# A change to a kernel

A Trainium2 kernel in Tile. Each change is traced through the code before it is run; then its result is given, and at the end why.

## The inputs

From the reference program:

~~~python
kernel_name = 'mk_adaln_d1_jaxref_r4_555c22'
~~~

The reference program's inputs, by name, type and shape:

~~~text
L0_attn_x: float32 [4, 512, 512]
L0_attn_Wq: float32 [512, 2048]
L0_attn_bq: float32 [2048]
L0_attn_Wk: float32 [512, 2048]
L0_attn_bk: float32 [2048]
L0_attn_Wv: float32 [512, 2048]
L0_attn_bv: float32 [2048]
L0_attn_Wo: float32 [2048, 512]
L0_attn_bo: float32 [512]
L0_ffn_gate_weight: float32 [8, 512]
L0_ffn_w_gate: float32 [8, 352, 512]
L0_ffn_w_up: float32 [8, 352, 512]
L0_ffn_w_down: float32 [8, 512, 352]
L0_ffn_sw_gate: float32 [704, 512]
L0_ffn_sw_up: float32 [704, 512]
L0_ffn_sw_down: float32 [512, 704]
L0_c: float32 [4, 512]
L0_wmod: float32 [512, 3072]
~~~

## The kernel

This version passes the check below. Parts that the changes do not touch are left out, as marked.

~~~python
from contextlib import ExitStack
import concourse.bass as bass
import concourse.tile as tile
from concourse import mybir
from concourse._compat import with_exitstack
from concourse.masks import make_causal_mask, make_identity
F32 = mybir.dt.float32
AF = mybir.ActivationFunctionType
ALU = mybir.AluOpType
AX = mybir.AxisListType
PSUM = bass.MemoryType.PSUM
P = 128
B, S, D = 4, 512, 512
H, DH = 16, 128
NE, F, NSH = 8, 352, 2
NC = D // P
NTB = S // P
GH = 4
NG = H // GH
# ... lines 20 to 27 left out
TOPK = 2
# ... lines 29 to 35 left out
SA, CA, GA, SB, CB, GB = range(6)
# ... lines 37 to 55 left out
):
# ... lines 57 to 59 left out
    const = ctx.enter_context(tc.tile_pool(name="const", bufs=1))
    psum = ctx.enter_context(tc.tile_pool(name="psum", bufs=2, space=PSUM))
    small = ctx.enter_context(tc.tile_pool(name="small", bufs=4))
    work = ctx.enter_context(tc.tile_pool(name="work", bufs=2))
    banks = ExitStack()
    attention = True
    psum2 = banks.enter_context(tc.tile_pool(name="psum2", bufs=1, space=PSUM))
    def bank(tag, name):
        if tag in ("ps", "pt"):
            return psum.tile([P, 512], F32, tag=tag, name=name)
        bufs = {"w": 3, "po": 1}.get(tag) if attention else 2
        return psum2.tile([P, 512], F32, tag=tag, bufs=bufs, name=name)
# ... lines 72 to 77 left out
    before = const.tile([P, P], F32, name="before")
    nc.gpsimd.affine_select(
# ... lines 80 to 82 left out
        fill=0.0,
# ... lines 84 to 87 left out
    rank = const.tile([P, NE], F32, name="rank")
    slot0 = const.tile([P, NE], F32, name="slot0")
    full = const.tile([P, B * NTB], F32, name="full")
    ltri = const.tile([P, NE, NE], F32, name="ltri")
    tileno = const.tile([P, NT], F32, name="tileno")
    nc.gpsimd.memset(ltri, 0.0)
    for e in range(NE):
        nc.gpsimd.memset(rank[:, e : e + 1], float(NE - e))
# ... lines 96 to 103 left out
    dram = ctx.enter_context(tc.tile_pool(name="dram", bufs=1, space=bass.MemoryType.DRAM))
    xs = dram.tile([NROW, D], F32, name="xs")
    ys = dram.tile([NT * P, D], F32, name="ys")
    cT = const.tile([P, NC, B], F32, name="cT")
    nc.sync.dma_start(out=cT, in_=cond)
    bqT = const.tile([P, H], F32, name="bqT")
    bkT = const.tile([P, H], F32, name="bkT")
    bvT = const.tile([P, H], F32, name="bvT")
    gwT = const.tile([P, NC, NE], F32, name="gwT")
    mod = const.tile([P, 2, NC, B], F32, name="mod")
    hots = [const.tile([P, B * NTB, NE], F32, name=f"hots_{k}") for k in range(TOPK)]
    cw = [const.tile([P, B * NTB], F32, name=f"cw_{k}") for k in range(TOPK)]
    slots = [const.tile([P, B * NTB], I32, name=f"slots_{k}") for k in range(TOPK)]
# ... lines 117 to 133 stand in the diff
        )
        return wm
    def modulate(sec, wm):
        pm = bank("ps", f"pm_{sec}")[:B, :]
        for c in range(NC):
            nc.tensor.matmul(
                pm, lhsT=cs[:, c, :], rhs=wm[:, c, :], start=(c == 0), stop=(c == NC - 1)
            )
        row = work.tile([B, D], F32, tag="gy", name=f"row_{sec}")
        if sec in (CA, CB):
            nc.vector.tensor_scalar_add(row, pm, 1.0)
        elif sec in (SA, SB):
            nc.vector.tensor_copy(row, pm)
        else:
            sgn = work.tile([B, D], F32, tag="gy", name=f"sgn_{sec}")
            nc.vector.tensor_scalar(sgn, pm, 0.0, 2.0, op0=ALU.is_ge, op1=ALU.mult)
# ... lines 150 to 154 left out
        if sec in (SA, CA):
            pt = bank("pt", f"pmt_{sec}")
            for c in range(NC):
                nc.tensor.transpose(
                    pt[:, c * B : (c + 1) * B], row[:, c * P : (c + 1) * P], ident[:B, :B]
                )
            nc.vector.tensor_copy(
                mod[:, sec].rearrange("p c b -> p (c b)"), pt[:, : NC * B]
            )
        else:
            nc.sync.dma_start(out=mod_rows[sec], in_=row)
    def spread(dst, sec, b=None):
        if b is None:
            src = mod_rows[sec].unsqueeze(0).to_broadcast([P, B, D])
        else:
            src = mod_rows[sec, b : b + 1, :].to_broadcast([P, D])
        nc.sync.dma_start(out=dst, in_=src)
    right = ExitStack()
# ... lines 173 to 192 stand in the diff
                op1=ALU.mult,
            )
        return xh
    def turned_block(b, n, xh, c):
        pt = bank("pt", f"pln_{n}_{b}_{c}")
        for t in range(NTB):
            nc.tensor.transpose(
# ... lines 200 to 217 stand in the diff
            for k in range(2)
        ]
        spread(rows[0], CB, b)
        spread(rows[1], SB, b)
        for t in range(NTB):
            nc.vector.tensor_mul(xh[:, t, :], xh[:, t, :], rows[0])
            nc.gpsimd.tensor_add(xh[:, t, :], xh[:, t, :], rows[1])
    def bc(a):
        return a.unsqueeze(2).to_broadcast([P, NTB, NE])
    def route(b, xh):
        def t8(tag):
# ... lines 229 to 254 stand in the diff
        nc.vector.tensor_reduce(red, sc, AX.X, ALU.add)
        nc.vector.reciprocal(red, red)
        nc.vector.tensor_tensor(sc, sc, bc(red), ALU.mult)
        blks = slice(b * NTB, (b + 1) * NTB)
        def top(k):
            best, first = t1(f"m{k}"), t1(f"f{k}")
            hot = hots[k][:, blks, :]
            nc.vector.tensor_reduce(best, sc, AX.X, ALU.max)
            nc.vector.tensor_tensor(hot, sc, bc(best), ALU.is_equal)
            nc.vector.tensor_tensor(
                hot, hot, rank.unsqueeze(1).to_broadcast([P, NTB, NE]), ALU.mult
            )
            nc.vector.tensor_reduce(first, hot, AX.X, ALU.max)
            nc.vector.tensor_tensor(hot, hot, bc(first), ALU.is_equal)
            return best, hot
        m1, hot1 = top(0)
        nc.vector.scalar_tensor_tensor(
            sc, hot1, -2.0, sc, op0=ALU.mult, op1=ALU.add
        )
        m2, hot2 = top(1)
        den = t1("den")
        nc.vector.tensor_add(den, m1, m2)
        nc.vector.tensor_scalar_add(den, den, 1e-20)
        nc.vector.reciprocal(den, den)
        nc.vector.tensor_mul(cw[0][:, blks], m1, den)
        nc.vector.tensor_mul(cw[1][:, blks], m2, den)
        yield
        hit = t8("hit")
# ... lines 283 to 286 left out
        pr = bank("pt", f"prk_{b}")[:, : NTB * NE]
# ... lines 288 to 297 left out
        nc.vector.tensor_tensor(
            at[:, blks, :],
            pr.rearrange("p (t e) -> p t e", e=NE),
            slot0.unsqueeze(1).to_broadcast([P, NTB, NE]),
            ALU.add,
        )
        for k, hot in ((0, hot1), (1, hot2)):
            mine, slot = t8("mine"), t1("slot")
            nc.vector.tensor_mul(mine, hot, at[:, blks, :])
            nc.vector.tensor_reduce(slot, mine, AX.X, ALU.add)
# ... lines 308 to 320 left out
    def plan_tiles(shp):
# ... lines 322 to 329 left out
        count = t("count", NE)
# ... lines 331 to 337 left out
        upto = t("upto", NE, NE)
        nc.vector.tensor_tensor(upto, ltri, over(tiles, NE), ALU.mult)
        ends = t("ends", NE)
        nc.vector.tensor_reduce(ends, upto, AX.X, ALU.add)
        past = t("past", NT, NE)
        nc.vector.tensor_tensor(past, each(tileno, NE), over(ends, NT), ALU.is_ge)
        which = t("which", NT)
        nc.vector.tensor_reduce(which, past, AX.X, ALU.add)
        nc.vector.tensor_scalar_min(which, which, float(NE - 1))
        expert_of = t("expert_of", NT, dt=I32)
        nc.vector.tensor_copy(expert_of, which)
        step = t("step", NE)
        nc.vector.tensor_scalar(
            step, tiles, float(-P), float(CAP), op0=ALU.mult, op1=ALU.add
        )
        nc.vector.tensor_tensor(past, past, over(step, NT), ALU.mult)
        nc.vector.tensor_reduce(which, past, AX.X, ALU.add)
        nc.vector.scalar_tensor_tensor(
            which, tileno, float(P), which, op0=ALU.mult, op1=ALU.add
# ... lines 357 to 359 left out
        move = t("move", NE)
        nc.vector.tensor_sub(move, ends, tiles)
        nc.vector.scalar_tensor_tensor(
            move, move, float(P), slot0, op0=ALU.mult, op1=ALU.subtract
# ... lines 364 to 366 left out
        for k in range(TOPK):
            mine, row, found = t("mine", B * NTB, NE), t("row", B * NTB), t(f"rows{k}", B * NTB, dt=I32)
            nc.vector.tensor_mul(mine, hots[k], at)
            nc.vector.tensor_reduce(row, mine, AX.X, ALU.add)
            nc.vector.tensor_copy(found, row)
            rows.append(found)
# ... lines 373 to 379 left out
    def sums_of_b(eng, w):
        eng.tensor_sub(w[:, 4], w[:, 3], w[:, 1])
        eng.tensor_sub(w[:, 1], w[:, 1], w[:, 0])
        eng.tensor_sub(w[:, 5], w[:, 3], w[:, 1])
        eng.tensor_sub(w[:, 6], w[:, 5], w[:, 2])
    att = left.enter_context(tc.tile_pool(name="att", bufs=2))
    wts = right.enter_context(tc.tile_pool(name="wts", bufs=2, side="right"))
    def seven(name, n, mm, take):
        def product(k):
            w = bank("w", f"w{k}_{name}")[:, :n]
            mm(k - 1, w)
# ... lines 391 to 407 stand in the diff
    def load_wq(j):
        w = wts.tile([P, 7, 2, DH], F32, tag="wq", name="wq")
        nc.sync.dma_start(out=w[:, :4].rearrange("p q c n -> p (q c n)"), in_=wq[j])
        sums_of_a(nc.gpsimd, w)
        return w
    def load_wk(i):
        w = wts.tile([P, 7, 2, DH], F32, tag="wk", name="wk")
        nc.sync.dma_start(out=w[:, :4].rearrange("p q c n -> p (q c n)"), in_=wk[i])
        sums_of_a(nc.gpsimd, w)
        return w
    def load_wv(g):
        w = wts.tile([P, 7, 2, 2 * DH], F32, tag="wv", bufs=1, name="wv")
# ... lines 420 to 422 left out
    def load_wo(b, g):
        w = att.tile([P, 2, 7, HW], F32, tag="wo", bufs=1, name=f"wo_{b}_{g}")
        nc.sync.dma_start(
            out=w[:, :, :4, :].rearrange("p h q n -> p h (q n)"),
            in_=wo[g].rearrange("p (h q) -> p h q", h=2),
        )
        nc.gpsimd.tensor_mul(
            w[:, :, :4, :].rearrange("p h (k s) n -> p h k (s n)", k=2),
            w[:, :, :4, :].rearrange("p h (k s) n -> p h k (s n)", k=2),
            ga_bc[b].unsqueeze(1).unsqueeze(1).to_broadcast([P, 2, 2, D]),
        )
        sums_of_b(nc.gpsimd, w.rearrange("p h q n -> p q h n"))
        return w
    def project_q(b, j, w, qT):
        def mm(i, dst):
            sa, sb_ = PROD[i]
            for c in range(2):
                nc.tensor.matmul(
                    dst,
                    lhsT=w[:, sa, c, :],
                    rhs=h7[b][:, sb_, c, :],
                    start=c == 0,
                    stop=c == 1,
                )
# ... lines 447 to 458 stand in the diff
            {
                "p1": lambda o, p: nc.scalar.activation(o, p, AF.Identity, bias=bias),
                "u2": lambda o, p, u: nc.vector.tensor_add(o, p, u),
# ... lines 462 to 476 stand in the diff
                for c in range(2):
                    nc.tensor.matmul(
                        dst[:, q * HW : (q + 1) * HW],
                        lhsT=ws2[q][:, sa, c, :],
                        rhs=h7[b][:, sb_, c, :],
                        start=q == 0 and c == 0,
                        stop=q == 1 and c == 1,
                    )
        def out(r, s):
            return kT[:, :, r, s * HW : (s + 1) * HW]
        def by_pair(a):
            return a.rearrange("p (q n) -> p q n", q=2)
        def biased(o, p, biases, scale=1.0):
            for q in range(2):
                nc.scalar.activation(
                    o[:, q], p[:, q], AF.Identity, bias=biases[q], scale=scale
                )
        def add(o, p, u, scale=qscale):
            nc.vector.scalar_tensor_tensor(
                o, by_pair(p), scale, by_pair(u), op0=ALU.mult, op1=ALU.add
            )
# ... lines 498 to 512 stand in the diff
            {
                "p1": lambda o, p: biased(by_pair(o), by_pair(p), bias, qscale),
                "u2": lambda o, p, u: add(by_pair(o), p, u),
                "u3": u3,
                "p5": lambda o, p: nc.scalar.mul(o, p, qscale),
                "22": lambda p5, u3: nc.gpsimd.tensor_add(
# ... lines 519 to 529 stand in the diff
        def mm(k, dst):
            sa, sb_ = PROD[k]
            for t2 in range(2):
                for c in range(2):
                    nc.tensor.matmul(
                        dst[:, t2 * HW : (t2 + 1) * HW],
                        lhsT=h7[b][:, sb_, c, t2 * P : (t2 + 1) * P],
                        rhs=w[:, sa, c, :],
# ... lines 538 to 550 stand in the diff
            {
                "p1": lambda o, p: nc.scalar.copy(o, p),
                "u2": lambda o, p, u: nc.vector.tensor_add(o, p, u),
                "u3": lambda o, p, u: nc.vector.tensor_add(o, p, u),
                "p5": lambda o, p: nc.scalar.copy(o, p),
                "22": lambda p5, u3: nc.gpsimd.tensor_add(
# ... lines 557 to 564 stand in the diff
        def mm(k, dst):
            sa, sb_ = PROD[k]
            for t2 in range(2):
                for hp in range(2):
                    nc.tensor.matmul(
                        dst[:, t2 * HW : (t2 + 1) * HW],
                        lhsT=oSs[hp][:, sa, t2 * P : (t2 + 1) * P],
                        rhs=w[:, hp, sb_, :],
                        start=t2 == 0 and hp == 0,
                        stop=t2 == 1 and hp == 1,
                    )
        def into(r, s):
            return xres[b][:, 2 * r : 2 * r + 2, s * HW : (s + 1) * HW]
# ... lines 578 to 584 stand in the diff
            nc.vector.tensor_sub(into(1, 0), into(1, 0), halves(p))
            add(nc.gpsimd, 1, 0, u3)
# ... lines 587 to 593 stand in the diff
            {
                "p1": lambda o, p: nc.scalar.copy(o, p),
                "u2": lambda o, p, u: nc.vector.tensor_add(o, p, u),
                "u3": lambda o, p, u: nc.vector.tensor_add(o, p, u),
                "p5": lambda o, p: nc.scalar.copy(o, p),
                "22": lambda p5, u3: add(nc.gpsimd, 1, 1, p5, u3),
                "21": less,
                "11": first,
                "12": last,
            },
# ... lines 604 to 611 stand in the diff
            ps = bank("ps", f"ps_{name}_{i}")
            q0 = h * S + i * P
            nc.tensor.matmul(
                ps[:, :n],
                lhsT=qT[:, q0 : q0 + P],
                rhs=kT[:, u // 2, u % 2, :n],
                start=True,
                stop=True,
            )
# ... lines 621 to 638 stand in the diff
            pt = bank("pt", f"ppt_{name}_{js[0]}")
            at = 0
            for j in js:
                for i in range(j, NTB):
                    nc.tensor.transpose(
                        pt[:, at : at + P],
                        prob[:, QO[i] + j * P : QO[i] + (j + 1) * P],
                        ident,
# ... lines 647 to 661 stand in the diff
            )
        nc.scalar.activation(
            oS[:, u % 2 : 4 : 2, :],
            po.rearrange("p (s n) -> p s n", s=2),
            AF.Identity,
            bias=bvT[:, h : h + 1],
# ... lines 668 to 676 stand in the diff
    wq_t = [load_wq(0), load_wq(1)]
    wv_t = [load_wv(0)]
# ... lines 679 to 690 stand in the diff
        gbo = work.tile([P, D], F32, tag="gy", name=f"gbo_{b}")
        nc.gpsimd.tensor_mul(gbo, bo_bc, ga_bc[b])
# ... lines 693 to 776 stand in the diff
                        with_bias(0)
                        wos[0] = load_wo(0, 0)
                    if mods:
# ... lines 780 to 793 stand in the diff
                        out=xs[k * n * P : (k + 1) * n * P, :].rearrange(
                            "(p n) (c w) -> p (n c) w", p=P, w=P
                        ),
                        in_=nothing.unsqueeze(1).to_broadcast([P, n * NC, P]),
                    )
            if G == NGB - 1:
                right.close()
# ... lines 801 to 808 stand in the diff
    attention = False
    psum2 = banks.enter_context(tc.tile_pool(name="psum3", bufs=2, space=PSUM))
    gb_bc = moe.tile([P, B, D], F32, tag="gb_bc", bufs=1, name="gb_bc")
    sgu = ws.rearrange("p (w c f) -> p w c f", w=2, c=NC)
    sdn = moe.tile([P, len(SCH), D], F32, tag="sdn", bufs=1, name="sdn")
    def shared_hidden(b, k):
        f0, fn = SCH[k]
        pg = bank("pj", f"pga_{b}_{k}")
        pu = bank("ps", f"pup_{b}_{k}")
        for w, ps in enumerate((pg, pu)):
            for c in range(NC):
                nc.tensor.matmul(
                    ps[:fn, :],
                    lhsT=sgu[:, w, c, f0 : f0 + fn],
                    rhs=h2s[b][:, c, :],
                    start=(c == 0),
                    stop=(c == NC - 1),
                )
        sg = moe.tile([P, S], F32, tag="sg", name=f"sg_{b}_{k}")
        nc.scalar.activation(sg[:fn, :], pg[:fn, :], AF.Silu)
        hid = moe.tile([P, S], F32, tag="hid", bufs=len(SCH) + 1, name=f"hid_{b}_{k}")
        nc.vector.tensor_mul(hid[:fn, :], sg[:fn, :], pu[:fn, :])
        return hid
    def shared_down(b, hids):
        for t in range(NTB):
            pd = bank("po", f"pd_{b}_{t}")
            for k, (_, fn) in enumerate(SCH):
# ... lines 836 to 843 left out
            sy = work.tile([P, D], F32, tag="gy", name=f"sy_{bt}")
            nc.vector.tensor_mul(sy, pd, gb_bc[:, b, :])
            nc.gpsimd.tensor_add(xres[b][:, t, :], xres[b][:, t, :], sy)
            if b >= half:
                finish(bt)
    wgu = [moe.tile([P, EGU], F32, tag=f"wgu{j}", bufs=1, name=f"wgu{j}") for j in range(2)]
    wdn = [moe.tile([P, EW - EGU], F32, tag=f"wdn{j}", bufs=1, name=f"wdn{j}") for j in range(2)]
# ... lines 851 to 857 left out
    def load_in(i):
        expert[i] = e = nc.sync.value_load(
            expert_of[0:1, i : i + 1], min_val=0, max_val=NE - 1
# ... lines 861 to 878 left out
    def tile_in(i, xt):
        pt = bank("pt", f"pxt_{i}")
# ... lines 881 to 890 left out
        for k, ps in enumerate((pg, pu)):
# ... lines 892 to 905 left out
    def tile_turn(i, ht):
        pt = bank("pt", f"pht_{i}")
# ... lines 908 to 910 left out
        nc.vector.tensor_copy(
            hT_t[:, 0:2, :].rearrange("p k s -> p (k s)"), pt[:, : 2 * P]
        )
        nc.scalar.copy(hT_t[:96, 2, :], pt[:96, 2 * P : 3 * P])
        return hT_t
    def tile_down(i, hT_t):
        py = bank("po", f"pyt_{i}")
        for k, (_, fn) in enumerate(FCH):
            nc.tensor.matmul(
                py,
                lhsT=hT_t[:fn, k, :],
                rhs=wdn[i % 2][:fn, k * D : (k + 1) * D],
# ... lines 923 to 925 left out
        yt = moe.tile([P, D], F32, tag="yt", name=f"yt_{i}")
        nc.scalar.copy(yt, py)
# ... lines 928 to 930 left out
    half = B // 2
    def finish(bt):
        b, t = divmod(bt, NTB)
        nc.sync.dma_start(out=out[b, t * P : (t + 1) * P, :], in_=xres[b][:, t, :])
    y_sb = []
    def fetch(n, bt):
        if not y_sb:
            y_sb.append(work.tile([P, 2, TOPK, D], F32, tag="xh", bufs=1, name="y_sb"))
# ... lines 939 to 946 left out
    def combine(n, bt):
        b, t = divmod(bt, NTB)
        y1, y2 = (y_sb[0][:, n % 2, k, :] for k in range(TOPK))
        nc.vector.tensor_scalar_mul(y1, y1, cw[0][:, bt : bt + 1])
        nc.vector.scalar_tensor_tensor(
            y2, y2, cw[1][:, bt : bt + 1], y1, op0=ALU.mult, op1=ALU.add
        )
        nc.vector.tensor_mul(y2, y2, gb_bc[:, b, :])
        nc.gpsimd.tensor_add(xres[b][:, t, :], xres[b][:, t, :], y2)
        if b < half:
            finish(bt)
    with tc.manual_schedule(engines={ENG.PE, ENG.DVE, ENG.Activation, ENG.SP}):
        def load_h2(b):
            h2s[b] = moe.tile([P, NC, S], F32, tag="h2", bufs=2, name=f"h2s_{b}")
            nc.sync.dma_start(out=h2s[b].rearrange("p c s -> p (c s)"), in_=h2[b])
        load_h2(0)
        nc.sync.dma_start(
            out=sdn.rearrange("p k d -> p (k d)"), in_=wshr[:, 2 * NC * FS :]
# ... lines 965 to 971 stand in the diff
        first, rest = steps[: len(steps) // 2], steps[len(steps) // 2 :]
        hids = {b: [] for b in range(B)}
        def shared(b, k):
            hids[b].append(shared_hidden(b, k))
            if k == 0 and b % half > 0:
                shared_down(b - 1, hids.pop(b - 1))
        for n, step in enumerate(first):
            shared(*step)
            if n == 0:
                xh = normed(B - 1, 2)
                by_rows(B - 1, xh)
            elif n == 2:
# ... lines 984 to 995 stand in the diff
                load_down(1)
            elif n == 10:
                xts = {0: load_rows(0), 1: load_rows(1)}
        shared_down(half - 1, hids.pop(half - 1))
        turned = {0: tile_in(0, xts.pop(0))}
        flat, made = {}, {}
        for i in range(NT + 1):
            if i < NT:
                ht = tile_hidden(i, turned.pop(i))
# ... lines 1005 to 1007 left out
                if i + 1 < NT:
                    turned[i + 1] = tile_in(i + 1, xts.pop(i + 1))
            if i >= 1:
                yt = tile_down(i - 1, flat.pop(i - 1))
# ... lines 1012 to 1017 left out
        for n, step in enumerate(rest):
# ... lines 1019 to 1021 left out
            elif n <= len(order) // 2:
# ... lines 1023 to 1026 left out
            shared(*step)
        shared_down(B - 1, hids.pop(B - 1))
# ... lines 1029 to 1031 left out
def kernel(**inputs):
    import numpy as np
    import concourse.bacc as bacc
    from concourse.bass_utils import run_bass_kernel_spmd
    a = {k.removeprefix("L0_"): np.asarray(v) for k, v in inputs.items()}
    def per_head(v):
        return v.reshape(H, DH).T
# ... lines 1039 to 1044 left out
    def chunked(w):
        return w.T.reshape(NC, P, w.shape[0]).transpose(1, 0, 2)
# ... lines 1047 to 1091 left out
    for name, v in given.items():
        v = np.ascontiguousarray(v)
        arrays[f"in_{name}_dram"] = v
        args.append(
            nc.dram_tensor(
# ... lines 1097 to 1099 left out
    args.append(nc.dram_tensor("out_0_dram", (B, S, D), F32, kind="ExternalOutput").ap())
# ... lines 1101 to 1104 left out
~~~

## The check

Each version is built for the chip and then run in the instruction-level simulator with its race detector on. The run must end, and the outputs must be finite and agree with the reference within bounds. A version can fail by a data race, a semaphore race, a deadlock, NaN or inf, wrong values, a read of memory that it has not written, or a refusal by the build. The simulator fills memory that was never written with NaN and refuses most reads of bytes that still belong to an earlier tile. Tile gives a tile its slot at its first write; tiles of one tag take their slots in the order in which the code first writes them, while other ready work may be reordered; a deadlock over slots is found when the kernel is built.

## Change 1, to the kernel above

~~~diff
--- before.py
+++ after.py
@@ -117,17 +117,14 @@
     at = const.tile([P, B * NTB, NE], F32, name="at")
     seen = const.tile([P, B * NTB + 1, NE], F32, name="seen")
     nc.gpsimd.memset(seen[:, 0, :], 0.0)
-    xr = dram.tile([B // 2, P, NTB * D], F32, name="xr")
+    xr = dram.tile([B - 1, P, NTB * D], F32, name="xr")
     h2 = dram.tile([B, P, NC * S], F32, name="h2")
     xres = {}
-    def load_x(b):
-        xres[b] = work.tile([P, NTB, D], F32, tag="xres", name=f"xres_{b}")
-        nc.sync.dma_start(out=xres[b], in_=x[b].rearrange("(t p) d -> p t d", p=P))
     mod_rows = dram.tile([6, B, D], F32, name="mod_rows")
     cs = small.tile([P, NC, B], F32, tag="cs", bufs=1, name="cs")
     nc.scalar.activation(cs, cT, AF.Silu)
     def load_wmod(pool, tag, sec):
-        wm = pool.tile([P, NC, D], F32, tag=tag, bufs=3 if tag == "qT" else 1, name=f"wm_{sec}")
+        wm = pool.tile([P, NC, D], F32, tag=tag, bufs=2 if tag == "kT" else 1, name=f"wm_{sec}")
         nc.sync.dma_start(
             out=wm,
             in_=wmod[:, sec * D : (sec + 1) * D].rearrange("(c p) n -> p c n", p=P),
@@ -173,20 +170,24 @@
     left = ExitStack()
     h2s = {}
     def normed(b, n):
+        if n == 1:
+            src = xh = late["first"]
+        else:
+            src = xres[b]
+            xh = work.tile([P, NTB, D], F32, tag="xh", bufs=1, name=f"xh_{n}_{b}")
         mv = small.tile([P, NTB, 2], F32, tag="mv", name=f"mv_{n}_{b}")
         for t in range(NTB):
             st = small.tile([P, 6], F32, tag="st", name=f"st_{n}_{b}_{t}")
-            nc.vector.bn_stats(st, xres[b][:, t, :])
+            nc.vector.bn_stats(st, src[:, t, :])
             nc.vector.bn_aggr(mv[:, t, :], st)
         rstd = small.tile([P, NTB], F32, tag="rstd", name=f"rstd_{n}_{b}")
         nc.vector.tensor_scalar_add(rstd, mv[:, :, 1], EPS)
         nc.vector.reciprocal(rstd, rstd)
         nc.scalar.activation(rstd, rstd, AF.Sqrt)
-        xh = work.tile([P, NTB, D], F32, tag="xh", bufs=1, name=f"xh_{n}_{b}")
         for t in range(NTB):
             nc.vector.tensor_scalar(
                 xh[:, t, :],
-                xres[b][:, t, :],
+                src[:, t, :],
                 mv[:, t, 0:1],
                 rstd[:, t : t + 1],
                 op0=ALU.subtract,
@@ -200,18 +201,17 @@
                 pt[:, t * P : (t + 1) * P], xh[:, t, c * P : (c + 1) * P], ident
             )
         return pt
-    def turn(b, xh, dst):
-        for c in range(NC):
-            pt = turned_block(b, 1, xh, c)
-            kh, c2 = divmod(c, 2)
-            nc.vector.tensor_scalar(
-                dst[:, 2 * kh : 2 * kh + 2, c2, :],
-                pt.rearrange("p (s w) -> p s w", s=2),
-                mod[:, CA, c, b : b + 1],
-                mod[:, SA, c, b : b + 1],
-                op0=ALU.mult,
-                op1=ALU.add,
-            )
+    def turn(b, c, xh, dst):
+        pt = turned_block(b, 1, xh, c)
+        kh, c2 = divmod(c, 2)
+        nc.vector.tensor_scalar(
+            dst[:, 2 * kh : 2 * kh + 2, c2, :],
+            pt.rearrange("p (s w) -> p s w", s=2),
+            mod[:, CA, c, b : b + 1],
+            mod[:, SA, c, b : b + 1],
+            op0=ALU.mult,
+            op1=ALU.add,
+        )
     def by_rows(b, xh):
         rows = [
             work.tile([P, D], F32, tag=f"rows{k}", bufs=1, name=f"rows{k}_{b}")
@@ -229,26 +229,36 @@
             return small.tile([P, NTB, NE], F32, tag=tag, bufs=2, name=f"{tag}_{b}")
         def t1(tag):
             return small.tile([P, NTB], F32, tag=tag, bufs=2, name=f"{tag}_{b}")
-        pl = bank("ps", f"prt_{b}")[:, : NTB * NE].rearrange("p (t e) -> p t e", e=NE)
+        sc, red = t8("sc"), t1("red")
+        hTs = {}
+        def logits(c):
+            pl = bank("w" if attention else "po", f"prt_{b}_{c}")[:, : NTB * NE]
+            for t in range(NTB):
+                nc.tensor.matmul(
+                    pl[:, t * NE : (t + 1) * NE],
+                    lhsT=hTs[c][:, t * P : (t + 1) * P],
+                    rhs=gwT[:, c, :],
+                    start=(t == 0),
+                    stop=(t == NTB - 1),
+                )
+            pl = pl.rearrange("p (t e) -> p t e", e=NE)
+            if c == 0:
+                nc.vector.tensor_copy(sc, pl)
+            else:
+                nc.vector.tensor_add(sc, sc, pl)
         for c in range(NC):
             pt = turned_block(b, 2, xh, c)
             if b + 1 < B:
-                hT = work.tile([P, S], F32, tag="gy", name=f"hT_{b}_{c}")
+                hTs[c] = work.tile([P, S], F32, tag="gy", name=f"hT_{b}_{c}")
             else:
-                hT = h2s[b][:, c, :]
-            nc.scalar.copy(hT, pt)
+                hTs[c] = h2s[b][:, c, :]
+            nc.scalar.copy(hTs[c], pt)
             if b + 1 < B:
-                nc.sync.dma_start(out=h2[b, :, c * S : (c + 1) * S], in_=hT)
-            for t in range(NTB):
-                nc.tensor.matmul(
-                    pl[:, t, :],
-                    lhsT=hT[:, t * P : (t + 1) * P],
-                    rhs=gwT[:, c, :],
-                    start=(c == 0 and t == 0),
-                    stop=(c == NC - 1 and t == NTB - 1),
-                )
-        sc, red = t8("sc"), t1("red")
-        nc.vector.tensor_copy(sc, pl)
+                nc.sync.dma_start(out=h2[b, :, c * S : (c + 1) * S], in_=hTs[c])
+            if c > 0:
+                logits(c - 1)
+            yield
+        logits(NC - 1)
         nc.vector.tensor_reduce(red, sc, AX.X, ALU.max)
         nc.vector.tensor_tensor(sc, sc, bc(red), ALU.subtract)
         nc.scalar.activation(sc, sc, AF.Exp)
@@ -391,17 +401,30 @@
             return w
         def tmp(k):
             return att.tile(
-                [P, S], F32, tag=k, bufs=2 if k == "u4" else 1, name=f"{k}_{name}"
-            )[:, :n]
-        p1, u2, u3, p5 = (tmp(k) for k in ("p1", "u2", "u3", "p5"))
+                [P, n], F32, tag=f"{k}_{n}", bufs=1, name=f"{k}_{name}"
+            )
+        p1, u2, u3 = (tmp(k) for k in ("p1", "u2", "u3"))
+        p5 = tmp("p5") if "p5" in take else None
         take["p1"](p1, product(1))
+        yield
         take["u2"](u2, product(6), p1)
+        yield
         take["u3"](u3, product(7), u2)
-        take["p5"](p5, product(5))
-        take["22"](p5, u3)
+        yield
+        w5 = product(5)
+        if "p5" in take:
+            take["p5"](p5, w5)
+        take["22"](p5 if "p5" in take else w5, u3)
+        u4 = None
+        if "u4" in take:
+            u4 = tmp("u4")
+            take["u4"](u4, p5 if "p5" in take else w5, u2)
+        yield
         take["21"](product(4), u3)
+        yield
         take["11"](product(2), p1)
-        take["12"](product(3), p5, u2, tmp)
+        yield
+        take["12"](product(3), *((p5, u2) if u4 is None else (u4,)))
     sbk = const.tile([P, H], F32, name="sbk")
     dbk = const.tile([P, H // 2], F32, name="dbk")
     dbq = const.tile([P, H // 2], F32, name="dbq")
@@ -447,12 +470,8 @@
         tokens = qT.rearrange("p (t j) -> p t j", j=H)
         def out(r, s):
             return tokens[:, s * HW : (s + 1) * HW, j + r * (H // 2)]
-        def last(p, p5, u2, tmp):
-            u4 = tmp("u4")
-            nc.gpsimd.tensor_add(u4, p5, u2)
-            nc.vector.tensor_add(out(0, 1), p, u4)
         bias, d = bqT[:, j : j + 1], dbq[:, j : j + 1]
-        seven(
+        yield from seven(
             f"q_{b}_{j}",
             HW,
             mm,
@@ -462,15 +481,14 @@
                 "u3": lambda o, p, u: nc.vector.scalar_tensor_tensor(
                     o, p, d, u, op0=ALU.add, op1=ALU.add
                 ),
-                "p5": lambda o, p: nc.scalar.copy(o, p),
-                "22": lambda p5, u3: nc.gpsimd.tensor_add(out(1, 1), p5, u3),
+                "22": lambda p, u3: nc.vector.tensor_add(out(1, 1), p, u3),
+                "u4": lambda o, p, u2: nc.vector.tensor_add(o, p, u2),
                 "21": lambda p, u3: nc.vector.tensor_sub(out(1, 0), u3, p),
                 "11": lambda p, p1: nc.vector.tensor_add(out(0, 0), p, p1),
-                "12": last,
+                "12": lambda p, u4: nc.vector.tensor_add(out(0, 1), p, u4),
             },
         )
-    def project_k(b, g, ws2):
-        kT = att.tile([P, 2, 2, S], F32, tag="kT", bufs=1, name=f"kT_{b}_{g}")
+    def project_k(b, g, ws2, kT):
         def mm(k, dst):
             sa, sb_ = PROD[k]
             for q in range(2):
@@ -498,15 +516,11 @@
         i = g * 2
         bias = [sbk[:, 2 * k : 2 * k + 1] for k in (i, i + 1)]
         d = [dbk[:, k : k + 1] for k in (i, i + 1)]
-        def last(p, p5, u2, tmp):
-            u4 = tmp("u4")
-            nc.gpsimd.tensor_add(u4, p5, u2)
-            add(out(0, 1), p, u4)
         def u3(o, p, u):
-            ub = att.tile([P, S], F32, tag="u4", bufs=2, name=f"u4_{b}_{g}")
+            ub = att.tile([P, S], F32, tag="u4_512", bufs=1, name=f"ub_{b}_{g}")
             biased(by_pair(ub), by_pair(u), d)
             add(by_pair(o), p, ub)
-        seven(
+        yield from seven(
             f"k_{b}_{g}",
             S,
             mm,
@@ -519,11 +533,11 @@
                     out(1, 1), by_pair(p5), by_pair(u3)
                 ),
                 "21": lambda p, u3: add(out(1, 0), p, u3, -qscale),
+                "u4": lambda o, p5, u2: nc.gpsimd.tensor_add(o, p5, u2),
                 "11": lambda p, p1: add(out(0, 0), p, p1),
-                "12": last,
+                "12": lambda p, u4: add(out(0, 1), p, u4),
             },
         )
-        return kT
     def halves(a):
         return a.rearrange("p (t n) -> p t n", t=2)
     def project_v(b, g, w, v):
@@ -538,13 +552,9 @@
                         start=t2 == 0 and c == 0,
                         stop=t2 == 1 and c == 1,
                     )
-        def last(p, p5, u2, tmp):
-            u4 = tmp("u4")
-            nc.gpsimd.tensor_add(u4, p5, u2)
-            nc.vector.tensor_add(out(0, 1), halves(p), halves(u4))
         def out(r, s):
             return v[:, 2 * s : 2 * s + 2, r * HW : (r + 1) * HW]
-        seven(
+        yield from seven(
             f"v_{b}_{g}",
             S,
             mm,
@@ -557,8 +567,9 @@
                     out(1, 1), halves(p5), halves(u3)
                 ),
                 "21": lambda p, u3: nc.vector.tensor_sub(out(1, 0), halves(u3), halves(p)),
+                "u4": lambda o, p5, u2: nc.gpsimd.tensor_add(o, p5, u2),
                 "11": lambda p, p1: nc.vector.tensor_add(out(0, 0), halves(p), halves(p1)),
-                "12": last,
+                "12": lambda p, u4: nc.vector.tensor_add(out(0, 1), halves(p), halves(u4)),
             },
         )
     def project_out(b, g, oSs, w):
@@ -578,7 +589,7 @@
         def add(eng, r, s, *terms):
             for t in terms:
                 eng.tensor_add(into(r, s), into(r, s), halves(t))
-        def last(p, p5, u2, tmp):
+        def last(p, p5, u2):
             add(nc.vector, 0, 1, p)
             add(nc.gpsimd, 0, 1, p5, u2)
         def less(p, u3):
@@ -587,7 +598,7 @@
         def first(p, p1):
             add(nc.vector, 0, 0, p)
             add(nc.gpsimd, 0, 0, p1)
-        seven(
+        yield from seven(
             f"o_{b}_{g}",
             S,
             mm,
@@ -604,8 +615,7 @@
         )
     QO = [i * (i + 1) // 2 * P for i in range(NTB)]
     KO = [0, 512, 896, 1152]
-    def scores(name, u, h, qT, kT):
-        prob = att.tile([P, 10 * P], F32, tag="prob", name=f"prob_{name}")
+    def scores(name, u, h, qT, kT, prob):
         rsum = small.tile([P, NTB], F32, tag="rsum", name=f"rsum_{name}")
         for i in range(NTB):
             n = (i + 1) * P
@@ -621,18 +631,17 @@
             nc.vector.tensor_add(ps[:, n - P : n], ps[:, n - P : n], cmask)
             nmax = small.tile([P, 1], F32, tag="nmax", name=f"nmax_{name}_{i}")
             nc.vector.tensor_reduce(nmax, ps[:, :n], AX.X, ALU.max, negate=True)
+            blk = prob[:, QO[i] : QO[i] + n]
             nc.scalar.activation(
-                prob[:, QO[i] : QO[i] + n],
-                ps[:, :n],
-                AF.Exp,
-                bias=nmax,
-                accum_out=rsum[:, i : i + 1],
-            )
-        nc.vector.reciprocal(rsum, rsum)
-        for i in range(NTB):
-            blk = prob[:, QO[i] : QO[i] + (i + 1) * P]
-            nc.vector.tensor_scalar_mul(blk, blk, rsum[:, i : i + 1])
-        return prob
+                blk, ps[:, :n], AF.Exp, bias=nmax, accum_out=rsum[:, i : i + 1]
+            )
+            if i + 1 == NTB:
+                nc.vector.reciprocal(rsum, rsum)
+                for k in range(NTB):
+                    blk = prob[:, QO[k] : QO[k] + (k + 1) * P]
+                    nc.scalar.mul(blk, blk, rsum[:, k : k + 1])
+            else:
+                yield
     def attend(name, u, h, prob, v, oS):
         probT = att.tile([P, 10 * P], F32, tag="probT", bufs=1, name=f"probT_{name}")
         for js in ((0,), (1,), (2, 3)):
@@ -647,15 +656,16 @@
                     )
                     at += P
             dst = probT[:, KO[js[0]] : KO[js[0]] + at]
-            if js[0] == 0:
+            if js[0] != 1:
                 nc.vector.tensor_copy(dst, pt[:, :at])
             else:
                 nc.scalar.copy(dst, pt[:, :at])
+            yield
         po = bank("po", f"po_{name}")
         for j in range(NTB):
             nc.tensor.matmul(
                 po[:, j * P :],
-                lhsT=v[:, j, u * DH : (u + 1) * DH],
+                lhsT=v()[:, j, u * DH : (u + 1) * DH],
                 rhs=probT[:, KO[j] : KO[j] + (NTB - j) * P],
                 start=(j == 0),
                 stop=(j == NTB - 1),
@@ -668,9 +678,18 @@
         )
         if u % 2 == 1:
             sums_of_a(nc.gpsimd, oS)
-    wm = load_wmod(work, "xh", SA)
-    load_x(0)
-    wm2 = load_wmod(att, "v", CA)
+    h7, ga_bc, late = {}, {}, {}
+    def load_first(b):
+        late["first"] = work.tile([P, NTB, D], F32, tag="xh", bufs=1, name=f"xh_1_{b}")
+        nc.sync.dma_start(
+            out=late["first"], in_=x[b].rearrange("(t p) d -> p t d", p=P)
+        )
+    def load_x(b):
+        xres[b] = work.tile([P, NTB, D], F32, tag="xres", bufs=1, name=f"xres_{b}")
+        nc.sync.dma_start(out=xres[b], in_=x[b].rearrange("(t p) d -> p t d", p=P))
+    wm = load_wmod(att, "v", SA)
+    load_first(0)
+    wm2 = load_wmod(att, "kT", CA)
     for dst, src in ((bqT, bq), (bkT, bk), (bvT, bv), (gwT, router)):
         nc.sync.dma_start(out=dst, in_=src)
     wk_t = [load_wk(0), load_wk(1)]
@@ -679,12 +698,15 @@
     nc.vector.tensor_scalar_mul(sbk, bkT, qscale)
     nc.vector.tensor_sub(dbk, sbk[:, 1:H:2], sbk[:, 0:H:2])
     nc.vector.tensor_sub(dbq, bqT[:, H // 2 :], bqT[:, : H // 2])
-    h7, ga_bc = {}, {}
     bo_bc = const.tile([P, D], F32, name="bo_bc")
-    def quadrants(b, xh):
+    def quadrants(b):
         h7[b] = att.tile([P, 7, 2, HW], F32, tag="h7", bufs=1, name=f"h7_{b}")
-        turn(b, xh, h7[b])
-        sums_of_b(nc.vector, h7[b])
+        for c in range(NC):
+            turn(b, c, late["first"], h7[b])
+            if c == NC - 1:
+                sums_of_b(nc.vector, h7[b])
+            else:
+                yield
     def with_bias(b):
         ga_bc[b] = att.tile([P, D], F32, tag="ga_bc", bufs=1, name=f"ga_bc_{b}")
         spread(ga_bc[b], GA, b)
@@ -693,84 +715,125 @@
         for t in range(NTB):
             nc.gpsimd.tensor_add(xres[b][:, t, :], xres[b][:, t, :], gbo)
     NGB = B * NG
-    vs, oSs, wos = {}, {}, {}
+    kTs, vs, oSs, wos, qTs = {}, {}, {}, {}, {}
     def next_k(G):
         b, g = divmod(G, NG)
-        kT = project_k(b, g, [wk_t.pop(0), wk_t.pop(0)])
+        kTs[G] = att.tile([P, 2, 2, S], F32, tag="kT", name=f"kT_{b}_{g}")
+        yield from project_k(b, g, [wk_t.pop(0), wk_t.pop(0)], kTs[G])
         if G + 1 < NGB:
             wk_t.extend(load_wk(2 * ((g + 1) % NG) + q) for q in range(2))
-        return kT
-    def next_q(b, j, qT):
-        project_q(b, j, wq_t.pop(0), qT)
+    def next_q(b, j):
+        if j == 0:
+            qTs[b] = att.tile([P, H * S], F32, tag="qT", bufs=1, name=f"qT_{b}")
+        yield from project_q(b, j, wq_t.pop(0), qTs[b])
         if j + 2 < H // 2 or b + 1 < B:
             wq_t.append(load_wq((j + 2) % (H // 2)))
+    def queries(b):
+        return in_order(*(next_q(b, j) for j in range(H // 2)))
     def next_v(G):
         b, g = divmod(G, NG)
         vs[G] = att.tile([P, NTB, GH * DH], F32, tag="v", bufs=1, name=f"v_{G}")
-        project_v(b, g, wv_t.pop(0), vs[G])
+        yield from project_v(b, g, wv_t.pop(0), vs[G])
         if G + 1 < NGB:
             wv_t.append(load_wv((g + 1) % NG))
     def next_o(G):
-        project_out(*divmod(G, NG), oSs.pop(G), wos.pop(G))
-        if G + 1 < NGB:
+        yield from project_out(*divmod(G, NG), oSs.pop(G), wos.pop(G))
+        if (G + 1) % NG:
             wos[G + 1] = load_wo(*divmod(G + 1, NG))
+    def first_half(G, u, prob):
+        b, g = divmod(G, NG)
+        yield from scores(f"{G}_{u}", u, g * GH + u, qTs[b], kTs[G], prob)
     def second_half(G, u, prob):
         if u % 2 == 0:
             oSs.setdefault(G, []).append(
                 att.tile([P, 7, HW], F32, tag="oS", name=f"oS_{G}_{u}")
             )
         h = G % NG * GH + u
-        attend(f"{G}_{u}", u, h, prob, vs[G], oSs[G][-1])
-    def queries(b):
-        return att.tile([P, H * S], F32, tag="qT", bufs=1, name=f"qT_{b}")
-    late = {}
-    def second_norm(b, step):
-        if step == 0:
-            late["xh"] = normed(b, 2)
-            by_rows(b, late["xh"])
-            if b < B // 2:
-                nc.sync.dma_start(out=xr[b], in_=xres[b].rearrange("p t d -> p (t d)"))
-        elif step == 1:
-            late["routing"] = route(b, late["xh"])
-            next(late["routing"])
-        else:
-            next(late["routing"])
+        yield from attend(f"{G}_{u}", u, h, prob, lambda: vs[G], oSs[G][-1])
+    def second_norm(b):
+        xh = normed(b, 2)
+        by_rows(b, xh)
+        if b < B - 1:
+            nc.sync.dma_start(out=xr[b], in_=xres[b].rearrange("p t d -> p (t d)"))
+        yield
+        yield from route(b, xh)
+    def by_turns(*gens):
+        gens = list(gens)
+        while gens:
+            for gen in list(gens):
+                if next(gen, gens) is gens:
+                    gens.remove(gen)
+                yield
+    def in_order(*gens):
+        for gen in gens:
+            while next(gen, gens) is not gens:
+                yield
+            yield
+    def weave(main, n, fill, count):
+        done = 0
+        for k in range(n):
+            next(main, None)
+            while done * n < count * (k + 1):
+                done += 1
+                next(fill, None)
+    def drain(gen):
+        for _ in gen:
+            pass
+    SEVEN = 7
     with tc.manual_schedule(engines={ENG.PE}):
         modulate(SA, wm)
         modulate(CA, wm2)
-        quadrants(0, normed(0, 1))
+        normed(0, 1)
+        drain(quadrants(0))
+        load_x(0)
         nc.sync.dma_start(out=bo_bc, in_=bo.to_broadcast([P, D]))
-        kT = next_k(0)
-        qT = queries(0)
-        for j in range(H // 2):
-            next_q(0, j, qT)
+        drain(next_k(0))
+        weave(queries(0), 8 * SEVEN, next_v(0), SEVEN)
         mods = [GA, SB, CB, GB]
         wm = load_wmod(work, "xh", mods[0])
         pending = None
+        fill = iter(())
         for G in range(NGB):
             b, g = divmod(G, NG)
             for u in range(GH):
-                prob = scores(f"{G}_{u}", u, g * GH + u, qT, kT)
-                if u == 1 and g > 0:
-                    next_o(G - 1)
-                elif u == 3 and G + 1 < NGB:
-                    if g + 1 == NG:
-                        qT_next = queries(b + 1)
-                    kT = next_k(G + 1)
+                prob = att.tile([P, 10 * P], F32, tag="prob", name=f"prob_{G}_{u}")
+                parts = [first_half(G, u, prob)]
                 if pending is not None:
-                    second_half(*pending)
+                    parts.append(second_half(*pending))
                 pending = (G, u, prob)
+                count = 0
                 if u == 0:
-                    next_v(G)
+                    fill = keys = next_k(G + 1) if g < 3 else iter(())
+                    count = 2
+                elif u == 1 and g > 0:
+                    fill = in_order(next_v(G), next_o(G - 1))
+                    count = 2 * SEVEN
+                elif u == 2 and g == 3 and b + 1 < B:
+                    fill = in_order(quadrants(b + 1), next_k(G + 1))
+                    count = NC
+                elif u == 2 and 0 < g < 3:
+                    fill = keys
+                    count = 2
+                else:
+                    count = 3 if g < 3 else SEVEN
+                if g == 0 and b > 0 and u < 3:
+                    if u == 0:
+                        late["second"] = second_norm(b - 1)
+                        next(late["second"])
+                    elif u == 1:
+                        fill = by_turns(fill, late["second"])
+                        count = 5
+                    else:
+                        count = 9
+                main = by_turns(*parts)
+                weave(main, 4 * len(parts), fill, count)
+                if u == 3 or (u == 1 and g > 0):
+                    drain(fill)
+                    fill = iter(())
                 if g == 3 and u == 3 and b + 1 < B:
-                    qT = qT_next
-                    for j in range(H // 2):
-                        if j == 2:
-                            second_half(*pending)
-                            pending = None
-                        elif j == 4:
-                            next_o(G)
-                        next_q(b + 1, j, qT)
+                    long = in_order(second_half(*pending), next_o(G), next_v(G + 1))
+                    weave(queries(b + 1), 8 * SEVEN, long, 4 + 2 * SEVEN)
+                    pending = None
                 if mods:
                     modulate(mods[0], wm)
                     if mods.pop(0) == GA:
@@ -780,14 +843,13 @@
                         wm = load_wmod(work, "xh", mods[0])
                 if b + 1 < B:
                     if (g, u) == (1, 2):
-                        load_x(b + 1)
-                    elif (g, u) == (2, 0):
-                        late["first"] = normed(b + 1, 1)
-                    elif (g, u) == (3, 1):
-                        quadrants(b + 1, late["first"])
-                        with_bias(b + 1)
-                if b > 0 and g == 0 and u < 3:
-                    second_norm(b - 1, u)
+                        load_first(b + 1)
+                    elif (g, u) == (2, 1):
+                        normed(b + 1, 1)
+                if b > 0 and (g, u) == (0, 3):
+                    load_x(b)
+                    with_bias(b)
+                    wos[G] = load_wo(b, 0)
                 if 1 <= G <= NFILL // GH + 1 and GH * (G - 1) + u < NFILL:
                     k, n = GH * (G - 1) + u, NROW // P // NFILL
                     nc.sync.dma_start(
@@ -801,8 +863,8 @@
         shp = right.enter_context(tc.tile_pool(name="shared", bufs=1, side="right"))
         ws = shp.tile([P, 2 * NC * FS], F32, name="ws")
         nc.sync.dma_start(out=ws, in_=wshr[:, : 2 * NC * FS])
-        second_half(*pending)
-        next_o(NGB - 1)
+        drain(second_half(*pending))
+        drain(next_o(NGB - 1))
     left.close()
     banks.close()
     moe = left.enter_context(tc.tile_pool(name="moe", bufs=2, reuse_waits="tile"))
@@ -965,7 +1027,7 @@
         )
         spread(gb_bc, GB)
         load_h2(1)
-        for b in range(half):
+        for b in range(B - 1):
             xres[b] = moe.tile([P, NTB, D], F32, tag=f"xr{b}", bufs=1, name=f"xr_{b}")
             nc.sync.dma_start(out=xres[b].rearrange("p t d -> p (t d)"), in_=xr[b])
         steps = [(b, k) for b in range(B) for k in range(len(SCH))]
@@ -984,12 +1046,13 @@
                 h2s[B - 1] = moe.tile([P, NC, S], F32, tag="h2b", bufs=1, name="h2s_last")
                 routing = route(B - 1, xh)
                 next(routing)
-            elif n == 5:
+            elif 2 < n < 7:
+                next(routing)
+            elif n == 7:
                 next(routing)
                 expert_of, row_of, rows = plan_tiles(shp)
-            elif n == 6:
                 load_h2(2)
-            elif n == 7:
+            elif n == 8:
                 load_in(0)
                 load_in(1)
                 load_down(0)
~~~

### Trace

1. Hunks in order.
- `xr` grows to B-1 = 3 rows, and `load_x` moves.
- `load_wmod` gets `bufs=2` for tag `kT`.
- `normed(b, 1)` works in place on `late["first"]` (tag `xh`, 1 slot).
- `turn` is split per block c.
- `route` becomes a generator with one PSUM bank per c (tag `w` or `po`) and adds its logits in `sc`.
- `seven` becomes a generator with 6 yields. Its temporaries get tag `f"{k}_{n}"`, `bufs=1`.
- The `project_*` functions yield; `u4` moves; q drops `p5`.
- `scores` and `attend` yield; `v` becomes a lambda.
- `xres` goes to 1 slot, and `kT` to the default 2 of `att`.
- The main loop is rebuilt with `weave`, `by_turns` and `in_order`.
- The tail loads three `xr` tiles and steps `routing` at n = 2..7.

2. Do the step counts of the helpers agree? `seven` runs six yields and a tail. In `in_order`, six results are yielded, then the exhausted call yields once: 7 = `SEVEN`. `scores` yields at i = 0, 1, 2 and ends at i = 3; `attend` yields three times and ends. Each takes 4 turns in `by_turns`, matching `4 * len(parts)`. The first weave makes 56 main calls and 7 fill calls, so `next_v(0)` finishes.

3. Is `vs[G]` present when `attend` calls `v()`? At (G, 1) with g > 0 there are 8 main calls and 14 fill calls. Before the eighth main call, which is the attend tail, `done*8 < 14*7` has let 13 fill calls through. The 7 of `next_v` are among them, so the dictionary entry and the PE order are right. For g = 0 the value comes from `long`, or from the start.

4. Route stepping in the tail: n = 2 makes one call, n = 3..6 four, n = 7 one, six in all. There are NC = 4 block yields, then the yield after `cw`. The sixth call runs the ranking, whose closing lines are left out; the earlier code also called a bare `next` to that place. This is consistent on what is printed.

5. `xres` with one slot: `second_norm(b-1)` reads and stores `xres[b-1]` at (0, 0) of the next batch, and `load_x(b)` comes at (0, 3), after `drain(fill)`. `next_o` of the last group ran in `long`. `xr` has rows 0..2, and `range(B - 1)` reads 0..2. This holds.

6. PSUM: `psum` holds ps and pt, 2 each; `psum2` holds w 3 and po 1: 8 banks. Each `logits(c)` starts with its own `start=(t == 0)` in a whole bank, so no open group shares it. `hTs[c]` is written while `hTs[c-1]` waits for its matmul: 2 `gy` slots suffice.

7. Space in the attention phase: temporaries were 4 × 2048 + 2 × 2048 = 12288 B. They are now 5 × 2048 + 4 × 1024 = 14336 B. `kT` adds 8192 and `xres` gives back 8192, so growth is 2048 B. `const` is partly left out, so a full total cannot be formed.

8. Now the temporaries under interleaving. Tag `f"{k}_{n}"` depends on n only: k, v and o all pass `S` = 512, so all three share `p1_512`, `u2_512` and `u3_512`, each `bufs=1`. Is one `seven` with n = 512 ever left unfinished while another starts?
- G = 0: `fill = keys = next_k(1)` takes 2 steps at u = 0 and 3 each at u = 1, 2, and `drain(fill)` at u = 3 is a backstop. Nothing else of width 512 runs. Clean.
- G = 1, u = 0: `fill = keys = next_k(2)`, `count = 2`. In `weave` with n = 8, `0 < 2` at k = 0 gives one call, `8 < 10` at k = 4 the second. These run `take["p1"](p1, product(1))` and `take["u2"](u2, product(6), p1)` for k. The drain condition `u == 3 or (u == 1 and g > 0)` is false, so `keys` stays suspended.
- G = 1, u = 1: `fill = in_order(next_v(G), next_o(G - 1))`, count 14, then drained. `keys` is not in it. It resumes only at u = 2, by `fill = keys`.

9. What holds k's `p1_512`? Its last reader is `take["11"](product(2), p1)`, in k's sixth step, that is, at G = 1, u = 3. The matmuls of that product(2) stand on PE after every matmul of `next_v(1)` and `next_o(0)`. Likewise `u2_512` is read by k's `u3` and `u4` steps, also later.

10. What does `next_v(1)` need? Its product(1) fills a `w` bank; `take["p1"]` copies it to a new `p1_512`, whose only slot k's p1 keeps. Hence that bank is not released. product(6) fills a second bank; its `u2` needs v's p1 and the held `u2_512`. product(7) fills the third. product(5) needs a fourth bank and tag `w` has 3, so its first matmul cannot start. k's own first two banks were read already, but its remaining products lie behind.

11. Could the scheduler run k's product(2) ahead to break this? The block is `tc.manual_schedule(engines={ENG.PE})`, which keeps PE in the written order. The Trainium skill also states that matmuls start and complete in program order. Freeing `p1_512` needs a matmul behind the blocked one. The cycle is closed: v's product(5) → a `w` bank → v's p1 copy → k's `p1_512` → k's product(2) → v's product(5).

12. Remaining place, oS: the tile of (G, 0) is first written by Activation at attend's end and waits for `next_o(G-1)`'s last matmuls, which PE can issue without that write. No second cycle there.

13. The slot cycle at G = 1 does not depend on timing, and a deadlock over slots is found at build. Space grows by only 2 KiB and is the minor alternative. The forecast is a deadlock, with v's temporaries waiting on the suspended key projection.

Verdict before the run: it deadlocks (chance of passing: 5 in 100).

### Result

The version deadlocked.

~~~text
DeadlockException: Deadlock detected!
Tile wo_0_1_1337 (needed by I-1338, InstDMACopy from kernel.py::448) is waiting for a slot of tag 'wo' of pool 'att' (bufs=1); all of that tag's slots are held by wo_0_0_838.
Tile wv_1251 (needed by I-1252, InstDMACopy from kernel.py::443) is waiting for a slot of tag 'wv' (without tag= or offset=, a tile's tag is its name) of pool 'wts' (bufs=1); all of that tag's slots are held by wv_720.
Tile wk_1480 (needed by I-1481, InstDMACopy from kernel.py::438) is waiting for a slot of tag 'wk' (without tag= or offset=, a tile's tag is its name) of pool 'wts' (bufs=2); all of that tag's slots are held by wk_969, wk_975.
Tile wq_2425 (needed by I-2426, InstDMACopy from kernel.py::433) is waiting for a slot of tag 'wq' (without tag= or offset=, a tile's tag is its name) of pool 'wts' (bufs=2); all of that tag's slots are held by wq_708, wq_759.
Tile xres_1_3256 (needed by I-3257, InstDMACopy from kernel.py::689) is waiting for a slot of tag 'xres' of pool 'work' (bufs=1); all of that tag's slots are held by xres_0_327.
Tile ga_bc_1_3258 (needed by I-3259, InstDMACopy from kernel.py::168) is waiting for a slot of tag 'ga_bc' of pool 'att' (bufs=1); all of that tag's slots are held by ga_bc_0_830.
Tile rows0_1_5017 (needed by I-5019, InstDMACopy from kernel.py::168) is waiting for a slot of tag 'rows0' of pool 'work' (bufs=1); all of that tag's slots are held by rows0_0_2850.
Tile rows1_1_5018 (needed by I-5020, InstDMACopy from kernel.py::168) is waiting for a slot of tag 'rows1' of pool 'work' (bufs=1); all of that tag's slots are held by rows1_0_2851.
Tile p1_v_0_1_1183 (needed by I-1192, InstTensorCopy from kernel.py::562) is waiting for a slot of tag 'p1_512' of pool 'att' (bufs=1); all of that tag's slots are held by p1_k_0_2_1106.
[cut]
~~~

## Trying a fix

Steps 8 to 11 found it: `p1_v_0_1_1183` (I-1192) waits for tag `p1_512`, held by `p1_k_0_2_1106`; the message is cut after that. A repair must keep `keys` unstarted until v and o finish; a second slot would cost space. G % 4 = 2 has the same overlap.

~~~diff
--- before.py
+++ after.py
@@ -805,5 +805,5 @@
                 if u == 0:
                     fill = keys = next_k(G + 1) if g < 3 else iter(())
-                    count = 2
+                    count = 2 if g == 0 else 0
                 elif u == 1 and g > 0:
                     fill = in_order(next_v(G), next_o(G - 1))
@@ -814,5 +814,5 @@
                 elif u == 2 and 0 < g < 3:
                     fill = keys
-                    count = 2
+                    count = SEVEN - 3
                 else:
                     count = 3 if g < 3 else SEVEN
~~~

For g = 1 and 2 the key projection now starts at u = 2, after v and o are drained, and takes 4 + 3 = 7 calls before the next group. At g = 0 no v or o step comes between its calls. No tile is added. The remaining risk is a race or slot cycle in later code that the deadlock hid. A pass is more likely than not. Chance of passing: 77 in 100.

The patched version passed the check.

The run confirms the cause and that the patch cures the fault for the check; the patched version was not run on a chip. The text's "must keep `keys` unstarted" is too strong: finishing `keys` before `next_v(G)` also gives k's temporaries their last readers first. The patch gives up the key steps woven into u = 0 for g = 1 and 2. The new count at u = 2 was not tested alone.

## Why change 1 failed

The deciding rule comes from the one-slot tags of `seven` and `tc.manual_schedule(engines={ENG.PE})`: the last reader of a one-slot tile must not need a matmul that PE's fixed order puts behind one that waits, directly or through a bank, for that slot. Before the change, `seven` had no `yield`, so each call wrote all of its products and their readers before the next call began.

On a chip. The build stops while the instructions are being ordered, so no program exists and nothing reaches a chip.

The trace in hindsight. The forecast was right. Steps 8 to 11 decided it, and the message's pair of tiles agrees with them. The wait for a fourth bank in step 10 is recounted from the code; no printed line of the message names it.

Step 1 is false where it says that "`route` becomes a generator". The version before the change already had the `yield` after the `cw` lines and was stepped with `next(late["routing"])`; the change adds a yield per block c.

Step 4 rested on left-out closing lines of `route`, and said so. The space total that step 7 left open raised no refusal in the patched version's run, and no second fault showed.

To carry over. When a straight-line routine becomes a generator that is suspended while another instance runs, check, for each tag whose slots the two share, that no last reader of a tile that holds a slot needs an instruction that an engine's fixed order puts behind one that waits, directly or through other tiles, for that slot.
